# A change to a kernel

A Trainium2 kernel in raw Bass. Each change is traced through the code before it is run; then its result is given, and at the end why.

## The inputs

The reference program's inputs, by name, type and shape:

~~~text
x: float32 [8, 128, 512]
ctx_4096: float32 [8, 128, 512]
mask_1x1xSxS2_ff0: float32 [1, 1, 128, 128]
L0_xattn_Wq: float32 [512, 512]
L0_xattn_Wk: float32 [512, 128]
L0_xattn_Wv: float32 [512, 128]
L0_xattn_Wo: float32 [512, 512]
L0_ffn_W_base: float32 [512, 512]
L0_ffn_b_base: float32 [512]
L0_ffn_W_router: float32 [8, 512]
L0_ffn_A_stack: float32 [8, 16, 512]
L0_ffn_B_stack: float32 [8, 512, 16]
L1_xattn_Wq: float32 [512, 512]
L1_xattn_bq: float32 [512]
L1_xattn_Wk: float32 [512, 512]
L1_xattn_bk: float32 [512]
L1_xattn_Wv: float32 [512, 512]
L1_xattn_bv: float32 [512]
L1_xattn_interference: float32 [16, 4, 4]
L1_xattn_amp: float32 [1]
L1_xattn_Wo: float32 [512, 512]
L1_xattn_bo: float32 [512]
L1_ffn_W_base: float32 [512, 512]
L1_ffn_b_base: float32 [512]
L1_ffn_W_router: float32 [8, 512]
L1_ffn_b_router: float32 [8]
L1_ffn_lora_A: float32 [8, 512, 16]
L1_ffn_lora_B: float32 [8, 16, 512]
L2_ffn_w1: int32 [5504, 64]
L2_ffn_s1: float32 [11008]
L2_ffn_w2: int32 [5504, 64]
L2_ffn_s2: float32 [11008]
L2_ffn_w3: int32 [5504, 64]
L2_ffn_s3: float32 [11008]
L3_xattn_q_proj_w: float32 [4096, 512]
L3_xattn_k_proj_w: float32 [1024, 512]
L3_xattn_v_proj_w: float32 [1024, 512]
L3_xattn_o_proj_w: float32 [512, 4096]
L3_xattn_q_norm_w: float32 [128]
L3_xattn_k_norm_w: float32 [128]
L3_ffn_route_w: float32 [8, 512]
L3_ffn_A: float32 [8, 16, 512]
L3_ffn_Bw: float32 [8, 512, 16]
~~~

## The kernel

This version passes the check below. Parts that the changes do not touch are left out, as marked.

~~~python
from contextlib import ExitStack
import numpy as np
import concourse.bass as bass
from concourse import mybir
from concourse.alu_op_type import AluOpType as ALU
ACT = mybir.ActivationFunctionType
AX = mybir.AxisListType
F32 = mybir.dt.float32
F32R = mybir.dt.float32r
F16 = mybir.dt.float16
BF16 = mybir.dt.bfloat16
I32 = mybir.dt.int32
U32 = mybir.dt.uint32
P = 128
B = 8
D = 512
KC = D // P
TOK = B * P
HALF = TOK // 2
HB = B // 2
EPS = 1e-5
# ... lines 22 to 28 left out
def split_passes(nc, out, stationary, moving, first, last):
    for n, (s, m) in enumerate(PASSES):
        ins = nc.tensor.matmul(out, stationary[s], moving[m], start=first and n == 0, stop=last and n == 2)
    return ins
def fp(ap):
    return ap.bitcast(F32)
def load_inputs(nc, c, d):
    with ExitStack() as ctx:
        raw = ctx.enter_context(nc.sbuf_tensor("ctx_raw", [P, KC, TOK], F32))
        loaded = c.sem("in_loaded")
        ctx_loaded = c.sem("ctx_loaded")
        high = c.sem("ctx_high")
# ... lines 41 to 70 left out
    n.stats_done, n.mv_done, n.var_ready = c.sem(t + "stats_done"), c.sem(t + "mv_done"), c.sem(t + "var_ready")
# ... lines 72 to 92 left out
def norm_transpose(nc, c, d, t, xnT, bias=None):
# ... lines 94 to 161 left out
def small_head_attention(nc, c, d, layer, xnT):
# ... lines 163 to 168 left out
    SCALE = (8 if own_kv else 16) ** -0.5
    N = B * SG
    t = f"a{layer}_"
    with ExitStack() as ctx:
        def sb(name, shape, dt=F32):
            return ctx.enter_context(nc.sbuf_tensor(t + name, shape, dt))
        def pair(name, shape, dt=F32R):
            return sb(name + "_hi", shape, dt), sb(name + "_lo", shape, dt)
        def sem(name):
            return c.sem(t + name)
        kTm = pair("kTm", [P, MASKS, TOK])
        qT = pair("qT", [P, 4 if own_kv else 1, TOK])
        wq, wk, wv, wo = pair("wq", [P, KC, P]), pair("wk", [P, KC, P]), pair("wv", [P, KC, P]), pair("wo", [P, D])
# ... lines 182 to 195 left out
        prob = sb("prob", [P, 2, HALF])
        pT = pair("pT", [P, 2, HALF], F16)
        o_raw, o_inv, o_sb = sb("o_raw", [P, 2, P]), sb("o_inv", [P, 2, HEADS]), sb("o_sb", [P, 2, P])
        oT = pair("oT", [P, 2, P])
        once_loaded = sem("once_loaded")
# ... lines 201 to 208 left out
        m_full = sem("m_full")
        m_high = sem("m_high")
        m_free = sem("m_free")
# ... lines 212 to 215 left out
        s_free = sem("s_free")
        p_ready = sem("p_ready")
# ... lines 218 to 223 left out
        S, PT, OB, M = c.bank[0:2], c.bank[2:4], c.bank[4:6], c.bank[6:8]
# ... lines 225 to 227 left out
        order = (["fq", "fk", "fv", "fb"] if own_kv else []) + ["q0", "q1"] + (["k0", "k1", "v0", "v1"] if own_kv else [])
# ... lines 229 to 231 left out
        by_act = [x for x in order if x[0] != "o" and x != "fb"]
        assert len(ahead) % 2 == 0 and len(order) % 2 == 0
        def tile(g, name):
            return ahead.index(name) if name in ahead else g * len(order) + (len(ahead) + order.index(name))
        def high(g, name):
            return ahead.index(name) if name in ahead else g * len(by_act) + (len(ahead) + by_act.index(name))
        def bank_of(name):
            return M[(ahead.index(name) if name in ahead else order.index(name)) % 2]
# ... lines 240 to 270 left out
            def split(raw, parts, highs, done):
                one = c.ones[:, 0:1].broadcast_to([P, raw.shape[1]]) if raw.ndim == 2 else \
                    c.ones[:, 0:1].unsqueeze(2).broadcast_to([P, raw.shape[1], raw.shape[2]])
                nc.gpsimd.tensor_tensor(parts[0], raw, one, ALU.mult).then_inc(split_high, 1)
                pool.wait_ge(split_high, highs + 1)
                nc.gpsimd.tensor_tensor(parts[1], raw, fp(parts[0]), ALU.subtract).then_inc(done, 1)
# ... lines 277 to 315 left out
            def take(g, name):
                pe.wait_ge(m_free, tile(g, name) + 1)
                return bank_of(name)
            def transposed(g, name, w, rhs, half):
                bank = take(g, name)
                for k in range(KC):
                    ins = split_passes(nc, bank[:, :], [x[:, k, :] for x in w],
                                       [x[:, k, half * HALF:(half + 1) * HALF] for x in rhs], k == 0, k == KC - 1)
                ins.then_inc(m_full, 1)
# ... lines 325 to 478 left out
        def _(dve):
# ... lines 480 to 492 left out
            def values(g, half):
                dve.wait_ge(m_high, high(g, f"v{half}") + 1)
                for u in range(HB):
# ... lines 496 to 498 left out
                    if own_kv:
                        src = src.rearrange("p (h e m) -> p h m e", h=4, m=4)
                        first = first.rearrange("p (h m) e -> p h m e", h=4)
# ... lines 502 to 505 left out
                    ins = nc.vector.tensor_tensor(out, src, first, ALU.subtract)
# ... lines 507 to 520 left out
            with dve.Fori(0, KC) as g:
# ... lines 522 to 540 left out
                else:
                    for half in range(2):
                        dve.wait_ge(m_high, high(g, f"q{half}") + 1)
                        cols = slice(half * HALF, (half + 1) * HALF)
                        nc.vector.tensor_tensor(qT[1][:, 0, cols], bank_of(f"q{half}")[:, :], fp(qT[0][:, 0, cols]),
                                                ALU.subtract).then_inc(m_free, 1)
                for n in range(N + 5):
# ... lines 548 to 558 left out
                    if ends(n - 2) is not None:
# ... lines 560 to 562 left out
                        sums = OB[r][:, 0:HEADS * VW].rearrange("p (h w) -> p h w", w=VW)
# ... lines 564 to 567 left out
                        if own_kv:
                            out = o_sb[:, r, :].rearrange("p (h e m) -> p h m e", h=4, m=4)
                            raw = o_raw[:, r, :].rearrange("p (h m e) -> p h m e", h=4, m=4)
                            inv = o_inv[:, r, :].rearrange("p (h m) -> p h m", h=4).unsqueeze(3).broadcast_to([P, 4, 4, DV])
                        else:
                            out = o_sb[:, r, :].rearrange("p (h e) -> p h e", h=HEADS)
                            raw = o_raw[:, r, :].rearrange("p (h e) -> p h e", h=HEADS)
                            inv = o_inv[:, r, :].unsqueeze(2).broadcast_to([P, HEADS, DV])
# ... lines 576 to 588 left out
class Chain:
    def __init__(self, eng, sem, base):
        self.eng, self.sem, self.base, self.n = eng, sem, base, 0
    def __call__(self, ins):
        ins.then_inc(self.sem, 1)
        self.n += 1
        self.eng.wait_ge(self.sem, self.base + self.n)
def moe_ffn(nc, c, d, layer):
    W = HB
    base = layer != 3
# ... lines 599 to 601 left out
    with ExitStack() as ctx:
        def sb(name, shape, dt=F32):
            return ctx.enter_context(nc.sbuf_tensor(t + name, shape, dt))
        def pair(name, shape, dt=F32R):
            return sb(name + "_hi", shape, dt), sb(name + "_lo", shape, dt)
        def sem(name):
            return c.sem(t + name)
        n = layernorm_steps(nc, c, t, ctx, W)
        xnT = pair("xnT", [P, W, KC, P])
# ... lines 611 to 613 left out
        if base:
            w0_raw, w0 = sb("w0_raw", [P, KC, D]), pair("w0", [P, KC, D])
# ... lines 616 to 620 left out
        index, index_f = sb("index", [P, W, EXPERTS], U32), sb("index_f", [P, W, EXPERTS])
# ... lines 622 to 633 left out
        gap_ready, exp_ready = sem("gap_ready"), sem("exp_ready")
# ... lines 635 to 702 left out
        def _(dve):
# ... lines 704 to 713 left out
            with dve.Fori(0, B // W) as it:
# ... lines 715 to 720 left out
                for u in range(W):
                    dve.wait_ge(h_full, it * W + (u + 1))
                    if layer == 1:
                        ins = nc.vector.tensor_tensor(logits[:, u, :], c.bank[u][:, LR:NA], router_bias[:, :], ALU.add)
# ... lines 725 to 762 left out
                for u in range(W):
                    ins = nc.vector.tensor_tensor(hs[:, u, :].rearrange("p (e r) -> p e r", e=EXPERTS),
# ... lines 765 to 777 left out
def context_attention(nc, c, d):
    W = HB
    t = "a2_"
    with ExitStack() as ctx:
        def sb(name, shape, dt=F32):
            return ctx.enter_context(nc.sbuf_tensor(t + name, shape, dt))
        def pair(name, shape, dt=F32R):
            return sb(name + "_hi", shape, dt), sb(name + "_lo", shape, dt)
        def sem(name):
            return c.sem(t + name)
        n = layernorm_steps(nc, c, t, ctx, W)
        xnT = pair("xnT", [P, W, KC, P])
        raw = sb("raw", [P, W, D])
        cx = pair("cx", [P, W, D])
        minus_max, sums, inv = sb("minus_max", [P, W]), sb("sums", [P, W]), sb("inv", [P, W])
        prob = sb("prob", [P, W, P])
# ... lines 794 to 796 left out
        s_full, max_ready, p_ready, inv_ready = sem("s_full"), sem("max_ready"), sem("p_ready"), sem("inv_ready")
# ... lines 798 to 851 left out
        def _(dve):
            dve.sem_inc(added, W)
            with dve.Fori(0, B // W) as it:
# ... lines 855 to 872 left out
                for u in range(W):
                    dve.wait_ge(out_full, it * W + (u + 1))
                    xb = c.x[:, bass.ds(it * W + u, 1), :].rearrange("p a n -> p (a n)")
                    nc.vector.scalar_tensor_tensor(xb, c.bank[u][:, :], inv[:, u:u + 1], xb, ALU.mult, ALU.add).then_inc(added, 1)
def gated_ffn(nc, c, d, xnT):
    t = "f2_"
    with ExitStack() as ctx:
        def sb(name, shape, dt=F32):
            return ctx.enter_context(nc.sbuf_tensor(t + name, shape, dt))
        def pair(name, shape, dt=F32R):
            return sb(name + "_hi", shape, dt), sb(name + "_lo", shape, dt)
        def sem(name):
            return c.sem(t + name)
# ... lines 886 to 926 left out
        def _(pool):
            def scale(ch):
                pool.wait_ge(scales_loaded, ch * 96 + 96)
                for w in range(3):
                    pool.wait_ge(as_float, ch * 3 + (w + 1))
                    nc.gpsimd.tensor_tensor(weight[:, w, :], weight[:, w, :], scales[:, w, :], ALU.mult).then_inc(weight_ready, 1)
            def low(ch):
                for w in range(3):
# ... lines 935 to 938 left out
                    nc.gpsimd.tensor_tensor(parts[w][1][:, :], weight[:, w, :], fp(parts[w][0][:, :]),
                                            ALU.subtract).then_inc(w_low if w < 2 else w2_low, 1)
# ... lines 941 to 944 left out
        def _(pe):
            def chunk(ch):
                pe.wait_ge(w_low, ch * 2 + 2)
                for half in range(2):
                    pe.wait_ge(hidden_ready, ch * 2 + (half + 1))
                    for w in range(2):
                        for k in range(KC):
                            ins = split_passes(nc, UP[2 * half + w][:, :], [x[:, k * P:(k + 1) * P] for x in parts[w]],
                                               [x[:, k, half * HALF:(half + 1) * HALF] for x in xnT], k == 0, k == KC - 1)
                        ins.then_inc(up_full, 1)
                pe.wait_ge(w2_low, ch + 1)
                for b in range(B):
                    if b % HB == 0:
                        pe.wait_ge(h_low, ch * 2 + (b // HB + 1))
                    pe.wait_ge(added, ch * B + (b + 1))
                    split_passes(nc, OUT[b % 4][:, :], [x[:, b * P:(b + 1) * P] for x in hT], [x[:, :] for x in parts[2]],
                                 True, True).then_inc(out_full, 1)
            with pe.Fori(0, HCH) as ch:
                chunk(ch)
        @block.scalar
        def _(act):
            def high(ch, w):
                act.wait_ge(weight_ready, ch * 3 + (w + 1))
                nc.scalar.copy(parts[w][0][:, :], weight[:, w, :]).then_inc(w_high if w < 2 else w2_high, 1)
            def to_float(ch):
                for w in range(3):
                    act.wait_ge(unpacked, ch * 3 + (w + 1))
                    nc.scalar.copy(weight[:, w, :], packed[:, w, :]).then_inc(as_float, 1)
            def chunk(ch, more):
                if more:
# ... lines 975 to 977 left out
                for half in range(2):
# ... lines 979 to 981 left out
                    nc.scalar.copy(hT[0][:, half * HALF:(half + 1) * HALF], hidden[:, half, :]).then_inc(h_high, 1)
                if more:
                    act.wait_ge(up_full, ch * 4 + 4)
                    high(ch + 1, 0)
                    high(ch + 1, 1)
                    act.wait_ge(out_full, ch * B + B)
                    high(ch + 1, 2)
            to_float(0)
            high(0, 0)
            high(0, 1)
            high(0, 2)
            with act.Fori(0, LAST) as ch:
# ... lines 994 to 996 left out
        def _(dve):
            def unpack(ch):
                dve.wait_ge(packed_loaded, ch * 16 + 16)
                for w in range(3):
                    by = shifts[:, 0:1].broadcast_to([P, D]) if w < 2 else shifts[:, 1:1 + D]
# ... lines 1002 to 1005 left out
            def chunk(ch, more):
                if more:
                    unpack(ch + 1)
                for half in range(2):
                    dve.wait_ge(up_full, ch * 4 + (2 * half + 2))
                    dve.wait_ge(gate_ready, ch * 2 + (half + 1))
                    nc.vector.tensor_tensor(hidden[:, half, :], UP[2 * half + 1][:, :], gate[:, half, :], ALU.mult).then_inc(hidden_ready, 1)
                    dve.wait_ge(h_high, ch * 2 + (half + 1))
                    cols = slice(half * HALF, (half + 1) * HALF)
                    nc.vector.tensor_tensor(hT[1][:, cols], hidden[:, half, :], fp(hT[0][:, cols]), ALU.subtract).then_inc(h_low, 1)
                for b in range(B):
                    dve.wait_ge(out_full, ch * B + (b + 1))
                    nc.vector.tensor_tensor(c.x[:, b, :], OUT[b % 4][:, :], c.x[:, b, :], ALU.add).then_inc(added, 1)
            dve.sem_inc(hidden_ready, 2)
            dve.sem_inc(added, 4)
            dve.wait_ge(shifts_loaded, 16)
            unpack(0)
# ... lines 1023 to 1034 stand in the diff
        def pair(name, shape, dt=F32R):
            return sb(name + "_hi", shape, dt), sb(name + "_lo", shape, dt)
# ... lines 1037 to 1051 stand in the diff
        minus_max, sums, inv = sb("minus_max", [P, 3, H]), sb("sums", [P, 3, H]), sb("inv", [P, 3, H])
        prob = sb("prob", [P, 3, H, P])
        pT = pair("pT", [P, HALF])
        oT = pair("oT", [P, H, P])
        once_loaded = sem("once_loaded")
# ... lines 1057 to 1068 stand in the diff
        max_ready, exp_ready, inv_ready = sem("max_ready"), sem("exp_ready"), sem("inv_ready")
# ... lines 1070 to 1090 stand in the diff
            sp.dma_start(norms[:, :], d["L3_norms"]).then_inc(once_loaded, 16)
            sp.dma_start(mask[:, :], d["mask"]).then_inc(once_loaded, 16)
            def load(g, name, width):
                sp.dma_start(raw[:, 0:width], d[name][bass.ds(g, 1)].rearrange("a p n -> (a p) n")).then_inc(raw_loaded, 16)
            load(0, "L3_wkv", 2 * D)
            sp.wait_ge(raw_split, 1)
            load(0, "L3_wq", 4 * D)
            sp.wait_ge(raw_split, 2)
            load(0, "L3_wo", 4 * D)
            with sp.Fori(1, G) as g:
                sp.wait_ge(raw_split, g * 3)
                load(g, "L3_wkv", 2 * D)
                sp.wait_ge(raw_split, g * 3 + 1)
                load(g, "L3_wq", 4 * D)
                sp.wait_ge(raw_split, g * 3 + 2)
# ... lines 1106 to 1196 stand in the diff
                        ins.then_inc(s_full, 1)
                    if 0 <= n - 4 < N:
# ... lines 1199 to 1208 stand in the diff
                        pe.wait_ge(pT_low, g * N + (b + 1))
                        split_passes(nc, OB[b % 2][:, :], [x[:, b, :] for x in v], [x[:, :] for x in pT], True, True).then_inc(o_full, 1)
                    if 0 <= n - 2 < N:
                        b = n - 2
                        pe.wait_ge(p_ready, g * N + (b + 1))
# ... lines 1214 to 1245 stand in the diff
                            ins = nc.scalar.activation(prob[:, n % 3, h, :], prob[:, n % 3, h, :], ACT.Exp,
                                                       bias=minus_max[:, n % 3, h:h + 1], accum_out=sums[:, n % 3, h:h + 1])
                        ins.then_inc(exp_ready, 1)
                    if 0 <= n - 2 < N:
                        b = n - 2
                        act.wait_ge(pT_full, g * N + (b + 1))
                        nc.scalar.copy(pT[0][:, :], PT[b % 2][:, :]).then_inc(pT_high, 1)
                    if 0 <= n - 3 < N:
# ... lines 1254 to 1324 stand in the diff
                        nc.vector.tensor_tensor(pT[1][:, :], PT[b % 2][:, :], fp(pT[0][:, :]), ALU.subtract).then_inc(pT_low, 1)
                    if 0 <= n - 3 < N:
                        b = n - 3
                        dve.wait_ge(o_high, g * N + (b + 1))
                        nc.vector.tensor_tensor(oT[1][:, :, :], OB[b % 2][:, :].rearrange("p (h t) -> p h t", h=H),
# ... lines 1330 to 1337 stand in the diff
        in_use = []
        def new_semaphore(name):
            in_use.append(nc.alloc_semaphore(name))
            return in_use[-1]
        def clear_semaphores():
            nc.clear_and_free_semaphores(in_use)
            in_use.clear()
            nc.all_engine_barrier()
        c.sem = new_semaphore
        c.x = ctx.enter_context(nc.sbuf_tensor("x", [P, B, D], F32))
        c.ctxT = [ctx.enter_context(nc.sbuf_tensor(f"ctxT_{n}", [P, KC, TOK], F32R)) for n in ("hi", "lo")]
        c.consts = ctx.enter_context(nc.sbuf_tensor("consts_sb", [P, CONSTS], F32))
        c.ones = ctx.enter_context(nc.sbuf_tensor("ones", [P, P], F32))
        c.scratch = ctx.enter_context(nc.sbuf_tensor("scratch", [P, 1], F32))
        c.minus_half = ctx.enter_context(nc.sbuf_tensor("minus_half", [P, 40], F32))
        c.ident = c.consts[:, IDENT:IDENT + P]
        c.bank = [ctx.enter_context(nc.psum_tensor(f"bank{n}", [P, HALF], F32)) for n in range(8)]
        load_inputs(nc, c, d)
        def with_xnT(t, body, bias=None):
            with ExitStack() as inner:
                xnT = [inner.enter_context(nc.sbuf_tensor(f"{t}_{n}", [P, KC, TOK], F32R)) for n in ("xnT_hi", "xnT_lo")]
                norm_transpose(nc, c, d, t + "_", xnT, bias)
                body(xnT)
        steps = [
            lambda: with_xnT("n0", lambda xnT: small_head_attention(nc, c, d, 0, xnT)),
            lambda: moe_ffn(nc, c, d, 0),
            lambda: with_xnT("n1", lambda xnT: small_head_attention(nc, c, d, 1, xnT), "L1_bo"),
            lambda: moe_ffn(nc, c, d, 1),
            lambda: context_attention(nc, c, d),
            lambda: with_xnT("n2", lambda xnT: gated_ffn(nc, c, d, xnT)),
            lambda: with_xnT("n3", lambda xnT: wide_head_attention(nc, c, d, xnT)),
            lambda: moe_ffn(nc, c, d, 3),
        ]
        for n, step in enumerate(steps):
# ... lines 1372 to 1375 left out
def layouts(a):
# ... lines 1377 to 1381 left out
    o["ctxT"] = rows(ctx.transpose(2, 0, 1).reshape(D, TOK))
# ... lines 1383 to 1391 left out
    inter = np.broadcast_to(f["L1_xattn_interference"].reshape(KC, 4, 1, 4, 4), (KC, 4, 8, 4, 4))
    o["L1_inter"] = inter.reshape(KC, P, 4).transpose(1, 0, 2)
    o["L1_amp"] = np.broadcast_to(f["L1_xattn_amp"].reshape(1, 1), (P, 1))
# ... lines 1395 to 1423 left out
    wq = f["L3_xattn_q_proj_w"].reshape(8, 4 * P, KC, P).transpose(0, 3, 2, 1)
    o["L3_wq"] = wq.reshape(8, P, 4 * D)
    wkv = [f[f"L3_xattn_{n}_proj_w"].reshape(8, P, KC, P).transpose(0, 3, 2, 1).reshape(8, P, D) for n in "kv"]
# ... lines 1427 to 1440 left out
~~~

## The check

Each version is built for the chip and then run in the instruction-level simulator with its race detector on. The run must end, and the outputs must be finite and agree with the reference within bounds. A version can fail by a data race, a semaphore race, a deadlock, NaN or inf, wrong values, a read of memory that it has not written, or a refusal by the build. The simulator fills memory that was never written with NaN and refuses most reads of bytes that still belong to an earlier tile.

## Change 1, to the kernel above

~~~diff
--- before.py
+++ after.py
@@ -1023,12 +1023,44 @@
             with dve.Fori(0, LAST) as ch:
                 chunk(ch, True)
             chunk(LAST, False)
+class Place:
+    def __init__(self, base, names):
+        self.base, self.names = base, names
+    def __call__(self, name):
+        return self.base + self.names.index(name)
 def wide_head_attention(nc, c, d, xnT):
     G, H = 8, 4
     t = "a3_"
-    SCALE = P ** -0.5
     N = B
-    LAGS = 5
+    TICKS = N + 5
+    LATE = {0: ["q10"], 1: ["q11"], 2: ["q12", "s10"], 3: ["q13", "s11"]}
+    EARLY = {8: ["k0", "k1"], 9: ["sk0", "v0", "sk1", "v1"], 10: ["q00", "w0", "q01"],
+             11: ["r0", "q02", "s00"], 12: ["r1", "q03", "w1", "s01"]}
+    early = [x for n in sorted(EARLY) for x in EARLY[n]]
+    body = []
+    for n in range(TICKS):
+        body += [f"o{n - 4}"] if 0 <= n - 4 < N else []
+        body += LATE.get(n, []) + EARLY.get(n, [])
+    assert len(early) % 2 == 0 and len(body) % 2 == 0
+    def by_act(names):
+        return [x for x in names if x[0] in "kqw"]
+    def squares(names):
+        return [x for x in names if x[0] in "kq"]
+    class Where:
+        def __init__(self, g):
+            first = g is None
+            names = early if first else body
+            def base(f):
+                return 0 if first else g * len(f(body)) + len(f(early))
+            self.tile = Place(base(list), names)
+            self.high = Place(base(by_act), by_act(names))
+            self.square = Place(base(squares), squares(names))
+            self.names = names
+        def bank(self, name):
+            return M[self.names.index(name) % 2]
+        def ring(self, name):
+            return squares(self.names).index(name) % 2
+    M = c.bank[6:8]
     with ExitStack() as ctx:
         def sb(name, shape, dt=F32):
             return ctx.enter_context(nc.sbuf_tensor(t + name, shape, dt))
@@ -1037,15 +1069,15 @@
         def sem(name):
             return c.sem(t + name)
         raw = sb("raw", [P, 4 * D])
-        wq, wo = pair("wq", [P, KC, H * P]), pair("wo", [P, H, D])
-        wkv = pair("wkv", [P, 2 * KC, P])
+        wq, wo = pair("wq", [P, KC * H * P]), pair("wo", [P, H * D])
+        wkv = pair("wkv", [P, 2 * KC * P])
         norms = sb("norms", [P, 2])
         mask = sb("mask", [P, P])
         square = sb("square", [P, 2, HALF])
         qT = pair("qT", [P, H, TOK])
         kT = pair("kT", [P, TOK])
         v = pair("v", [P, B, P])
-        held = sb("held", [P, TOK])
+        held_k, held_v = sb("held_k", [P, TOK]), sb("held_v", [P, TOK])
         diag = sb("diag", [P, HB, P])
         var_q, rq = sb("var_q", [P, B, H]), sb("rq", [P, B, H])
         var_k, rk = sb("var_k", [P, B]), sb("rk", [P, B])
@@ -1057,12 +1089,11 @@
         raw_loaded = sem("raw_loaded")
         raw_high = sem("raw_high")
         raw_split = sem("raw_split")
-        m_full, m_high = sem("m_full"), sem("m_high")
+        m_full = sem("m_full")
+        m_high = sem("m_high")
         m_free = sem("m_free")
-        ss_done = sem("ss_done")
-        var_ready = sem("var_ready")
-        rms_ready = sem("rms_ready")
-        rq_ready, diag_ready = sem("rq_ready"), sem("diag_ready")
+        rk_ready, rq_ready = sem("rk_ready"), sem("rq_ready")
+        diag_ready = sem("diag_ready")
         k_high, k_low = sem("k_high"), sem("k_low")
         s_full = sem("s_full")
         s_free = sem("s_free")
@@ -1070,21 +1101,7 @@
         p_ready = sem("p_ready")
         pT_full, pT_high, pT_low = sem("pT_full"), sem("pT_high"), sem("pT_low")
         o_full, o_high, o_low = sem("o_full"), sem("o_high"), sem("o_low")
-        S, PT, OB, M = c.bank[0:2], c.bank[2:4], c.bank[4:6], c.bank[6:8]
-        order = ["v0", "v1", "w0", "w1", "k0", "k1"] + [f"q{h}{a}" for h in range(2) for a in range(H)] + ["r0", "r1"]
-        order += [f"o{b}" for b in range(B)]
-        by_act = [x for x in order if x[0] in "wkq"]
-        squares = [x for x in order if x[0] in "kq"]
-        USES = 2 + N
-        assert len(order) % 2 == 0 and len(squares) % 2 == 0
-        def tile(g, name):
-            return g * len(order) + order.index(name)
-        def high(g, name):
-            return g * len(by_act) + by_act.index(name)
-        def squared(g, name):
-            return g * len(squares) + squares.index(name)
-        def bank_of(name):
-            return M[order.index(name) % 2]
+        S, PT, OB = c.bank[0:2], c.bank[2:4], c.bank[4:6]
         block = ctx.enter_context(nc.Block())
         @block.sync
         def _(sp):
@@ -1106,91 +1123,110 @@
                 load(g, "L3_wo", 4 * D)
         @block.gpsimd
         def _(pool):
-            def split(g, n, w, width):
-                pool.wait_ge(raw_loaded, g * 48 + (n * 16 + 16))
-                nc.gpsimd.tensor_tensor(w[0], raw[:, 0:width], c.ones[:, 0:1].broadcast_to([P, width]), ALU.mult).then_inc(raw_high, 1)
-                pool.wait_ge(raw_high, g * 3 + (n + 1))
-                nc.gpsimd.tensor_tensor(w[1], raw[:, 0:width], fp(w[0]), ALU.subtract).then_inc(raw_split, 1)
-            def flat(w):
-                return [x[:, :, :].rearrange("p a n -> p (a n)") for x in w]
-            def split_kv_q(g):
-                split(g, 0, flat(wkv), 2 * D)
-                split(g, 1, flat(wq), 4 * D)
-            def group(g):
-                split(g, 2, flat(wo), 4 * D)
-                pool.wait_ge(var_ready, g * 2 + 1)
-                nc.gpsimd.tensor_tensor(rk[:, :], var_k[:, :], c.minus_half[:, 0:B], ALU.pow).then_inc(rms_ready, 1)
-                pool.wait_ge(var_ready, g * 2 + 2)
-                nc.gpsimd.tensor_tensor(rq[:, :, :].rearrange("p b h -> p (b h)"), var_q[:, :, :].rearrange("p b h -> p (b h)"),
-                                        c.minus_half[:, 0:B * H], ALU.pow).then_inc(rms_ready, 1)
-                for b in range(B):
-                    pool.wait_ge(inv_ready, g * N + (b + 1))
-                    pool.wait_ge(exp_ready, g * N + (b + 1))
-                    nc.gpsimd.tensor_tensor(prob[:, b % 3, :, :], prob[:, b % 3, :, :],
-                                            inv[:, b % 3, :].unsqueeze(2).broadcast_to([P, H, P]), ALU.mult).then_inc(p_ready, 1)
-            split_kv_q(0)
-            group(0)
-            with pool.Fori(1, G) as g:
-                pool.wait_ge(m_free, tile(g - 1, f"o{B - 1}") + 3)
-                split_kv_q(g)
-                group(g)
+            def split(g, slab, piece):
+                w, first, pieces = ((wkv, 0, 2), (wq, 2, 4), (wo, 6, 4))[slab]
+                cols = slice(piece * D, (piece + 1) * D)
+                if piece == 0:
+                    pool.wait_ge(raw_loaded, g * 48 + (slab * 16 + 16))
+                nc.gpsimd.tensor_tensor(w[0][:, cols], raw[:, cols], c.ones[:, 0:1].broadcast_to([P, D]), ALU.mult).then_inc(raw_high, 1)
+                pool.wait_ge(raw_high, g * 10 + (first + piece + 1))
+                ins = nc.gpsimd.tensor_tensor(w[1][:, cols], raw[:, cols], fp(w[0][:, cols]), ALU.subtract)
+                if piece == pieces - 1:
+                    ins.then_inc(raw_split, 1)
+            def factors(g, w, name):
+                if name[:2] == "sk":
+                    half = int(name[2])
+                    cols = slice(half * HB, (half + 1) * HB)
+                    pool.wait_ge(m_free, w.tile(name) + 3)
+                    nc.gpsimd.tensor_tensor(rk[:, cols], var_k[:, cols], c.minus_half[:, 0:HB], ALU.pow).then_inc(rk_ready, 1)
+                elif name[0] == "s":
+                    half, j = int(name[1]), int(name[2])
+                    part = slice(half * HB, (half + 1) * HB), slice(2 * j, 2 * j + 2)
+                    pool.wait_ge(m_free, w.tile(name) + 3)
+                    nc.gpsimd.tensor_tensor(rq[:, part[0], part[1]], var_q[:, part[0], part[1]],
+                                            c.minus_half[:, 0:2 * HB].rearrange("p (b a) -> p b a", b=HB), ALU.pow).then_inc(rq_ready, 1)
+            def attention(g, w, more):
+                work = {0: [(2, 0), (2, 1)], 1: [(2, 2)], 2: [(2, 3)]}
+                if more:
+                    work |= {5: [(0, 0), (0, 1)], 6: [(1, 0)], 7: [(1, 1)], 8: [(1, 2)], 9: [(1, 3)]}
+                for n in range(TICKS):
+                    if 0 <= n - 1 < N:
+                        b = n - 1
+                        pool.wait_ge(inv_ready, g * N + (b + 1))
+                        nc.gpsimd.tensor_tensor(prob[:, b % 3, :, :], prob[:, b % 3, :, :],
+                                                inv[:, b % 3, :].unsqueeze(2).broadcast_to([P, H, P]), ALU.mult).then_inc(p_ready, 1)
+                    for name in LATE.get(n, []):
+                        factors(g, w, name)
+                    for slab, piece in work.get(n, []):
+                        if (slab, piece) == (2, 0):
+                            pool.wait_ge(m_free, w.tile.base + 2)
+                        if (slab, piece) == (1, 0):
+                            pool.wait_ge(m_free, w.tile("q13") + 3)
+                        split(g if slab == 2 else g + 1, slab, piece)
+                    if more:
+                        for name in EARLY.get(n, []):
+                            factors(g + 1, w, name)
+            for piece in range(2):
+                split(0, 0, piece)
+            for piece in range(4):
+                split(0, 1, piece)
+            for name in early:
+                factors(0, Where(None), name)
+            with pool.Fori(0, G - 1) as g:
+                attention(g, Where(g), True)
+            attention(G - 1, Where(G - 1), False)
         @block.tensor
         def _(pe):
-            def take(g, name):
-                pe.wait_ge(m_free, tile(g, name) + 1)
-                return bank_of(name)
-            def transposed(g, name, w, rhs, half):
-                bank = take(g, name)
+            def project(w, name, weights, rhs, half):
+                bank = w.bank(name)
                 for k in range(KC):
-                    ins = split_passes(nc, bank[:, :], [x[k] for x in w], [x[:, k, half * HALF:(half + 1) * HALF] for x in rhs],
+                    ins = split_passes(nc, bank[:, :], [x[k] for x in weights], [x[:, k, half * HALF:(half + 1) * HALF] for x in rhs],
                                        k == 0, k == KC - 1)
                 ins.then_inc(m_full, 1)
-            def sums_of_squares(g, name):
-                half = int(name[1])
-                pe.wait_ge(m_high, high(g, name) + 1)
-                for u in range(HB):
-                    b = half * HB + u
-                    out = S[0][:, b:b + 1] if name[0] == "k" else S[1][:, b * H + int(name[2]):b * H + int(name[2]) + 1]
-                    ins = nc.tensor.matmul(out, square[:, squares.index(name) % 2, u * P:(u + 1) * P], c.ones[:, 0:1],
-                                           start=True, stop=True)
-                ins.then_inc(ss_done, 1)
-            pe.wait_ge(once_loaded, 32)
-            with pe.Fori(0, G) as g:
-                pe.wait_ge(raw_split, g * 3 + 1)
-                for half in range(2):
-                    transposed(g, f"v{half}", [[x[:, KC + k, :] for k in range(KC)] for x in wkv], c.ctxT, half)
-                for half in range(2):
-                    bank = take(g, f"w{half}")
-                    pe.wait_ge(m_free, tile(g, f"v{half}") + 3)
+            def tile(g, w, name):
+                pe.wait_ge(m_free, w.tile(name) + 1)
+                bank = w.bank(name)
+                kind, half = name[0], int(name[-1] if name[:2] == "sk" else name[1])
+                if kind in "kv":
+                    if name == "k0":
+                        pe.wait_ge(raw_split, g * 3 + 1)
+                    o = 0 if kind == "k" else KC
+                    project(w, name, [[x[:, (o + k) * P:(o + k + 1) * P] for k in range(KC)] for x in wkv], c.ctxT, half)
+                elif kind == "q":
+                    if name == "q00":
+                        pe.wait_ge(raw_split, g * 3 + 2)
+                    a = int(name[2])
+                    project(w, name, [[x[:, (k * H + a) * P:(k * H + a + 1) * P] for k in range(KC)] for x in wq], xnT, half)
+                elif kind == "w":
+                    pe.wait_ge(m_free, w.tile(f"v{half}") + 3)
                     for u in range(HB):
                         b = half * HB + u
-                        ins = nc.tensor.transpose(bank[:, u * P:(u + 1) * P], held[:, b * P:(b + 1) * P], c.ident)
+                        ins = nc.tensor.transpose(bank[:, u * P:(u + 1) * P], held_v[:, b * P:(b + 1) * P], c.ident)
                     ins.then_inc(m_full, 1)
-                for half in range(2):
-                    transposed(g, f"k{half}", [[x[:, k, :] for k in range(KC)] for x in wkv], c.ctxT, half)
-                pe.wait_ge(raw_split, g * 3 + 2)
-                pe.wait_ge(s_free, g * USES + 1)
-                before = ["k0", "k1"]
-                for half in range(2):
-                    for a in range(H):
-                        transposed(g, f"q{half}{a}", [[x[:, k, a * P:(a + 1) * P] for k in range(KC)] for x in wq], xnT, half)
-                        name = before.pop(0)
-                        sums_of_squares(g, name)
-                        before.append(f"q{half}{a}")
-                for name in before:
-                    sums_of_squares(g, name)
-                for half in range(2):
-                    bank = take(g, f"r{half}")
+                elif kind == "r":
                     pe.wait_ge(diag_ready, g * 2 + (half + 1))
                     nc.tensor.matmul(bank[:, :], c.ones[:, :], diag[:, :, :].rearrange("p a n -> p (a n)"),
                                      start=True, stop=True).then_inc(m_full, 1)
-                for n in range(N + LAGS):
+                else:
+                    of = [f"k{half}"] if name[:2] == "sk" else [f"q{half}{2 * int(name[2]) + i}" for i in range(2)]
+                    pe.wait_ge(m_high, w.high(of[-1]) + 1)
+                    for i, q in enumerate(of):
+                        for u in range(HB):
+                            col = u * len(of) + i
+                            ins = nc.tensor.matmul(bank[:, col:col + 1], square[:, w.ring(q), u * P:(u + 1) * P], c.ones[:, 0:1],
+                                                   start=True, stop=True)
+                    ins.then_inc(m_full, 1)
+            def attention(g, w, more):
+                for n in range(TICKS):
                     if n < N:
-                        if n == 0:
+                        b = n
+                        if b == 0:
                             pe.wait_ge(k_low, g * 2 + 2)
-                            pe.wait_ge(m_free, tile(g, "q13") + 3)
-                        pe.wait_ge(s_free, g * USES + (n + 3))
-                        tok = slice(n * P, (n + 1) * P)
+                            pe.wait_ge(m_free, w.tile.base + 2)
+                        if b == HB:
+                            pe.wait_ge(m_free, w.tile("q13") + 3)
+                        pe.wait_ge(s_free, g * N + (n + 1))
+                        tok = slice(b * P, (b + 1) * P)
                         for h in range(H):
                             ins = split_passes(nc, S[n % 2][:, h * P:(h + 1) * P], [x[:, h, tok] for x in qT], [x[:, tok] for x in kT],
                                                True, True)
@@ -1199,10 +1235,11 @@
                         b = n - 4
                         if b == 0:
                             pe.wait_ge(raw_split, g * 3 + 3)
-                        bank = take(g, f"o{b}")
+                        pe.wait_ge(m_free, w.tile(f"o{b}") + 1)
                         pe.wait_ge(o_low, g * N + (b + 1))
                         for h in range(H):
-                            ins = split_passes(nc, bank[:, :], [x[:, h, :] for x in oT], [x[:, h, :] for x in wo], h == 0, h == H - 1)
+                            ins = split_passes(nc, w.bank(f"o{b}")[:, :], [x[:, h, :] for x in oT],
+                                               [x[:, h * D:(h + 1) * D] for x in wo], h == 0, h == H - 1)
                         ins.then_inc(m_full, 1)
                     if 0 <= n - 3 < N:
                         b = n - 3
@@ -1214,32 +1251,41 @@
                         for h in range(H):
                             ins = nc.tensor.transpose(PT[b % 2][:, h * P:(h + 1) * P], prob[:, b % 3, h, :], c.ident)
                         ins.then_inc(pT_full, 1)
+                    for name in LATE.get(n, []):
+                        tile(g, w, name)
+                    if more:
+                        for name in EARLY.get(n, []):
+                            tile(g + 1, w, name)
+            pe.wait_ge(once_loaded, 32)
+            for name in early:
+                tile(0, Where(None), name)
+            with pe.Fori(0, G - 1) as g:
+                attention(g, Where(g), True)
+            attention(G - 1, Where(G - 1), False)
         @block.scalar
         def _(act):
-            def copy_and_square(g, name, out, factor):
-                half = int(name[1])
-                act.wait_ge(m_full, tile(g, name) + 1)
-                if out is not None:
-                    nc.scalar.activation(out, bank_of(name)[:, :], ACT.Copy, scale=factor)
-                act.wait_ge(ss_done, squared(g, name) + 1)
-                nc.scalar.activation(square[:, squares.index(name) % 2, :], bank_of(name)[:, :], ACT.Square).then_inc(m_high, 1)
-            act.sem_inc(ss_done, 2)
-            act.wait_ge(once_loaded, 32)
-            with act.Fori(0, G) as g:
-                for half in range(2):
-                    act.wait_ge(m_full, tile(g, f"w{half}") + 1)
-                    nc.scalar.copy(v[0][:, half * HB:(half + 1) * HB, :], bank_of(f"w{half}")[:, :]
-                                   .rearrange("p (b n) -> p b n", b=HB)).then_inc(m_high, 1)
-                for half in range(2):
-                    copy_and_square(g, f"k{half}", None, None)
-                for half in range(2):
-                    for a in range(H):
-                        copy_and_square(g, f"q{half}{a}", qT[0][:, a, half * HALF:(half + 1) * HALF], norms[:, 0:1])
-                for half in range(2):
-                    act.wait_ge(m_free, tile(g, f"r{half}") + 3)
+            def tile(g, w, name):
+                kind, half = name[0], int(name[1]) if name[:2] != "sk" else 0
+                bank = w.bank(name)
+                if kind == "w":
+                    act.wait_ge(m_full, w.tile(name) + 1)
+                    nc.scalar.copy(v[0][:, half * HB:(half + 1) * HB, :], bank[:, :].rearrange("p (b n) -> p b n", b=HB)).then_inc(m_high, 1)
+                elif kind in "kq":
+                    act.wait_ge(m_full, w.tile(name) + 1)
+                    if kind == "q":
+                        nc.scalar.activation(qT[0][:, int(name[2]), half * HALF:(half + 1) * HALF], bank[:, :], ACT.Copy, scale=norms[:, 0:1])
+                    before = {"k0": "s11", "q00": "sk1", "q02": "s00", "q12": "s10"}.get(name)
+                    if name == "q10":
+                        act.wait_ge(m_full, w.tile.base)
+                    elif before in w.names:
+                        act.wait_ge(m_full, w.tile(before) + 1)
+                    nc.scalar.activation(square[:, w.ring(name), :], bank[:, :], ACT.Square).then_inc(m_high, 1)
+                elif kind == "r":
+                    act.wait_ge(m_free, w.tile(name) + 3)
                     cols = slice(half * HALF, (half + 1) * HALF)
-                    nc.scalar.copy(kT[0][:, cols], held[:, cols]).then_inc(k_high, 1)
-                for n in range(N + LAGS):
+                    nc.scalar.copy(kT[0][:, cols], held_k[:, cols]).then_inc(k_high, 1)
+            def attention(g, w, more):
+                for n in range(TICKS):
                     if n < N:
                         act.wait_ge(max_ready, g * N + (n + 1))
                         for h in range(H):
@@ -1254,71 +1300,83 @@
                         b = n - 3
                         act.wait_ge(o_full, g * N + (b + 1))
                         nc.scalar.copy(oT[0][:, :, :], OB[b % 2][:, :].rearrange("p (h t) -> p h t", h=H)).then_inc(o_high, 1)
+                    for name in LATE.get(n, []):
+                        tile(g, w, name)
+                    if more:
+                        for name in EARLY.get(n, []):
+                            tile(g + 1, w, name)
+            act.wait_ge(once_loaded, 32)
+            for name in early:
+                tile(0, Where(None), name)
+            with act.Fori(0, G - 1) as g:
+                attention(g, Where(g), True)
+            attention(G - 1, Where(G - 1), False)
         @block.vector
         def _(dve):
-            dve.sem_inc(m_free, 2)
-            dve.sem_inc(s_free, 2)
-            dve.wait_ge(once_loaded, 32)
-            with dve.Fori(0, G) as g:
-                for half in range(2):
-                    dve.wait_ge(m_full, tile(g, f"v{half}") + 1)
-                    nc.vector.tensor_copy(held[:, half * HALF:(half + 1) * HALF], bank_of(f"v{half}")[:, :]).then_inc(m_free, 1)
-                for half in range(2):
-                    dve.wait_ge(m_high, high(g, f"w{half}") + 1)
+            def diagonal(half):
+                nc.vector.tensor_tensor(diag[:, :, :], c.ident.unsqueeze(1).broadcast_to([P, HB, P]),
+                                        rk[:, half * HB:(half + 1) * HB].unsqueeze(2).broadcast_to([P, HB, P]),
+                                        ALU.mult).then_inc(diag_ready, 1)
+            def key_low(g, half):
+                cols = slice(half * HALF, (half + 1) * HALF)
+                dve.wait_ge(k_high, g * 2 + (half + 1))
+                nc.vector.tensor_tensor(kT[1][:, cols], held_k[:, cols], fp(kT[0][:, cols]), ALU.subtract).then_inc(k_low, 1)
+            def tile(g, w, name):
+                bank = w.bank(name)
+                if name[:2] == "sk":
+                    half = int(name[2])
+                    dve.wait_ge(m_full, w.tile(name) + 1)
+                    nc.vector.tensor_scalar(var_k[:, half * HB:(half + 1) * HB], bank[:, 0:HB], 1.0 / P, EPS,
+                                            ALU.mult, ALU.add).then_inc(m_free, 1)
+                    return
+                kind, half = name[0], int(name[1])
+                cols = slice(half * HALF, (half + 1) * HALF)
+                if kind == "s":
+                    j = int(name[2])
+                    dve.wait_ge(m_full, w.tile(name) + 1)
+                    nc.vector.tensor_scalar(var_q[:, half * HB:(half + 1) * HB, 2 * j:2 * j + 2],
+                                            bank[:, 0:2 * HB].rearrange("p (b a) -> p b a", a=2), P * EPS, None,
+                                            ALU.add).then_inc(m_free, 1)
+                    if half == 0:
+                        key_low(g, j)
+                elif kind == "v":
+                    dve.wait_ge(m_full, w.tile(name) + 1)
+                    nc.vector.tensor_copy(held_v[:, cols], bank[:, :]).then_inc(m_free, 1)
+                elif kind == "w":
                     part = slice(half * HB, (half + 1) * HB)
-                    nc.vector.tensor_tensor(v[1][:, part, :], bank_of(f"w{half}")[:, :].rearrange("p (b n) -> p b n", b=HB),
-                                            fp(v[0][:, part, :]), ALU.subtract).then_inc(m_free, 1)
-                for half in range(2):
-                    dve.wait_ge(m_high, high(g, f"k{half}") + 1)
-                    nc.vector.tensor_scalar(held[:, half * HALF:(half + 1) * HALF], bank_of(f"k{half}")[:, :], norms[:, 1:2], None,
-                                            ALU.mult).then_inc(m_free, 1)
-                for half in range(2):
-                    for a in range(H):
-                        name = f"q{half}{a}"
-                        cols = slice(half * HALF, (half + 1) * HALF)
-                        dve.wait_ge(m_high, high(g, name) + 1)
-                        nc.vector.scalar_tensor_tensor(qT[1][:, a, cols], bank_of(name)[:, :], norms[:, 0:1], fp(qT[0][:, a, cols]),
-                                                       ALU.mult, ALU.subtract).then_inc(m_free, 1)
-                        if name == "q01":
-                            dve.wait_ge(ss_done, squared(g, "k1") + 3)
-                            nc.vector.tensor_scalar(var_k[:, :], S[0][:, 0:B], 1.0 / P, EPS, ALU.mult, ALU.add).then_inc(var_ready, 1)
-                        if name == "q10":
-                            dve.wait_ge(rms_ready, g * 2 + 1)
-                            nc.vector.tensor_tensor(diag[:, :, :], c.ident.unsqueeze(1).broadcast_to([P, HB, P]),
-                                                    rk[:, 0:HB].unsqueeze(2).broadcast_to([P, HB, P]), ALU.mult).then_inc(diag_ready, 1)
-                dve.wait_ge(ss_done, squared(g, "q13") + 3)
-                nc.vector.tensor_scalar(var_q[:, :, :].rearrange("p b h -> p (b h)"), S[1][:, 0:B * H], 1.0 / P, EPS,
-                                        ALU.mult, ALU.add).then_inc(var_ready, 1)
-                dve.wait_ge(var_ready, g * 2 + 2)
-                dve.sem_inc(s_free, 2)
-                for half in range(2):
-                    dve.wait_ge(m_full, tile(g, f"r{half}") + 1)
+                    dve.wait_ge(m_high, w.high(name) + 1)
+                    nc.vector.tensor_tensor(v[1][:, part, :], bank[:, :].rearrange("p (b n) -> p b n", b=HB), fp(v[0][:, part, :]),
+                                            ALU.subtract).then_inc(m_free, 1)
+                elif kind == "k":
+                    dve.wait_ge(m_high, w.high(name) + 1)
+                    nc.vector.tensor_scalar(held_k[:, cols], bank[:, :], norms[:, 1:2], None, ALU.mult).then_inc(m_free, 1)
+                elif kind == "q":
+                    a = int(name[2])
+                    dve.wait_ge(m_high, w.high(name) + 1)
+                    nc.vector.scalar_tensor_tensor(qT[1][:, a, cols], bank[:, :], norms[:, 0:1], fp(qT[0][:, a, cols]),
+                                                   ALU.mult, ALU.subtract).then_inc(m_free, 1)
+                    if name == "q00":
+                        dve.wait_ge(rk_ready, g * 2 + 1)
+                        diagonal(0)
+                elif kind == "r":
+                    dve.wait_ge(m_full, w.tile(name) + 1)
                     if half == 0:
-                        nc.vector.tensor_tensor(diag[:, :, :], c.ident.unsqueeze(1).broadcast_to([P, HB, P]),
-                                                rk[:, HB:B].unsqueeze(2).broadcast_to([P, HB, P]), ALU.mult).then_inc(diag_ready, 1)
-                    cols = slice(half * HALF, (half + 1) * HALF)
-                    nc.vector.tensor_tensor(held[:, cols], bank_of(f"r{half}")[:, :], held[:, cols], ALU.mult).then_inc(m_free, 1)
-                for half in range(2):
-                    cols = slice(half * HALF, (half + 1) * HALF)
-                    dve.wait_ge(k_high, g * 2 + (half + 1))
-                    nc.vector.tensor_tensor(kT[1][:, cols], held[:, cols], fp(kT[0][:, cols]), ALU.subtract).then_inc(k_low, 1)
-                dve.wait_ge(rms_ready, g * 2 + 2)
-                nc.vector.tensor_scalar(rq[:, :, :], rq[:, :, :], SCALE, None, ALU.mult).then_inc(rq_ready, 1)
-                dve.wait_ge(rq_ready, g + 1)
-                for n in range(N + LAGS):
+                        dve.wait_ge(rk_ready, g * 2 + 2)
+                        diagonal(1)
+                    nc.vector.tensor_tensor(held_k[:, cols], bank[:, :], held_k[:, cols], ALU.mult).then_inc(m_free, 1)
+            def attention(g, w, more):
+                for n in range(TICKS):
                     if n < N:
                         r = n % 3
+                        if n % HB == 0:
+                            dve.wait_ge(rq_ready, g * 4 + (2 * (n // HB) + 2))
                         dve.wait_ge(s_full, g * N + (n + 1))
                         for h in range(H):
                             ins = nc.vector.scalar_tensor_tensor(prob[:, r, h, :], S[n % 2][:, h * P:(h + 1) * P], rq[:, n, h:h + 1],
                                                                  mask[:, :], ALU.mult, ALU.add)
                         ins.then_inc(s_free, 1)
-                        dve.wait_ge(s_free, g * USES + (n + 5))
+                        dve.wait_ge(s_free, g * N + (n + 3))
                         nc.vector.tensor_reduce(minus_max[:, r, :], prob[:, r, :, :], AX.X, ALU.max, negate=True).then_inc(max_ready, 1)
-                    if 0 <= n - 1 < N:
-                        r = (n - 1) % 3
-                        dve.wait_ge(exp_ready, g * N + n)
-                        nc.vector.reciprocal(inv[:, r, :], sums[:, r, :]).then_inc(inv_ready, 1)
                     if 0 <= n - 2 < N:
                         b = n - 2
                         dve.wait_ge(pT_high, g * N + (b + 1))
@@ -1330,8 +1388,24 @@
                                                 fp(oT[0][:, :, :]), ALU.subtract).then_inc(o_low, 1)
                     if 0 <= n - 4 < N:
                         b = n - 4
-                        dve.wait_ge(m_full, tile(g, f"o{b}") + 1)
-                        nc.vector.tensor_tensor(c.x[:, b, :], bank_of(f"o{b}")[:, :], c.x[:, b, :], ALU.add).then_inc(m_free, 1)
+                        dve.wait_ge(m_full, w.tile(f"o{b}") + 1)
+                        nc.vector.tensor_tensor(c.x[:, b, :], w.bank(f"o{b}")[:, :], c.x[:, b, :], ALU.add).then_inc(m_free, 1)
+                    if n < N:
+                        dve.wait_ge(exp_ready, g * N + (n + 1))
+                        nc.vector.reciprocal(inv[:, n % 3, :], sums[:, n % 3, :]).then_inc(inv_ready, 1)
+                    for name in LATE.get(n, []):
+                        tile(g, w, name)
+                    if more:
+                        for name in EARLY.get(n, []):
+                            tile(g + 1, w, name)
+            dve.sem_inc(m_free, 2)
+            dve.sem_inc(s_free, 2)
+            dve.wait_ge(once_loaded, 32)
+            for name in early:
+                tile(0, Where(None), name)
+            with dve.Fori(0, G - 1) as g:
+                attention(g, Where(g), True)
+            attention(G - 1, Where(G - 1), False)
 def build(nc, d, upto=range(8)):
     with ExitStack() as ctx:
         c = Chip()
~~~

### Trace

1. Hunks in order.
 - Head: `Place`, `Where`, LATE/EARLY lists, `M` moved up, `SCALE` and `LAGS` removed.
 - Buffers: wq, wo, wkv flattened; `held` becomes held_k and held_v.
 - Semaphores: ss_done, var_ready, rms_ready dropped; rk_ready added; rq_ready moves to Pool.
 - Pool: split by 512-column pieces, `factors`, a ticked `attention`.
 - PE: sums of squares move from banks S to banks M; the next group's tiles go into ticks 8 to 12.
 - ACT: `copy_and_square` becomes `tile` with waits on m_full.
 - DVE: `tile`, `key_low`, `diagonal`; reciprocal moved into tick n; the last group is peeled with `more=False`.

2. Tile lists. `early` is k0 k1 sk0 v0 sk1 v1 q00 w0 q01 r0 q02 s00 r1 q03 w1 s01, 16 names. `body` is q10 0, q11 1, q12 2, s10 3, q13 4, s11 5, o0 to o3 6 to 9, o4 10, k0 11, k1 12, o5 13, sk0 14, v0 15, sk1 16, v1 17, o6 18, q00 19, w0 20, q01 21, o7 22, r0 23, q02 24, s00 25, r1 26, q03 27, w1 28, s01 29: 30 names. Both are even, so bank parity holds across groups. The base is `g * 30 + 16`.

3. Space. `held` doubles, by 4096 bytes. Per partition: ctxT 32768, x 16384, xnT 32768, ones 512, raw 8192, wq 16384, wo 16384, wkv 8192, mask 512, square 4096, qT 32768, kT 8192, v 8192, both helds 8192, diag 2048, prob 6144, pT 4096, oT 4096, together 209920. The identity and small tensors add about 1150, making about 211070 against the about 208 KiB that the Trainium skill's SBUF page leaves usable. The rest of CONSTS is not printed, so no refusal can be shown.

4. First trips of the early phase. DVE puts m_free at 2. Tile t waits `w.tile(name) + 1`, so t-1 tiles must be freed. sk0 (2) needs m_free 3, after k0, and m_high 1. Does the square ring lose data? It holds k0 0, k1 1, q00 0, q01 1, q02 0, q03 1. q00 waits for sk1 in m_full, which covers both k reads. q02 waits for s00, whose number 11 follows q02's 10. Does PE reach s00 without q02 being freed? s00 needs m_free 12, meaning tiles 0 to 9 freed, and m_high of q01. So it does, and there is no cycle.

5. Key path. DVE at q00 waits rk_ready 1; Pool's sk0 waits m_free 5, three freed tiles, all earlier in DVE's order. diagonal(1) rewrites diag only after m_full of r0; the next diagonal(0) comes after m_full of r1. ACT r0 waits m_free `tile + 3`, after DVE scaled held_k; key_low(0) at s00 waits k_high 1, which ACT gives before q02. It closes in both halves.

6. Factors. sums plus `P * EPS` to the power -0.5 equals the old rms factor times P ** -0.5, so the dropped SCALE is absorbed. rq_ready gains four per group in the order s00, s01, s10, s11; DVE waits `g * 4 + 2` at n=0 and `+ 4` at n=4. s11 is freed by DVE in tick 3, before that wait. Besides that freeing of s11, Pool's tick 3 needs only inv_ready 3, given in tick 2.

7. Weight slabs. wo's first piece waits m_free base+2, so the former o7 is over. wq waits for q13 freed. wkv at tick 5 follows inv_ready 5 of the group, which DVE gives long after the old v1. raw_high counts 2+4+4 per group against `g * 10`; raw_split stays three per group, as SP expects. Pool's pieces use the same partitions throughout, and the high part is waited on through raw_high.

8. Overlap of groups. kT is rewritten at tick 11 and qT half 0 at tick 10; scores end at tick 7, and ACT has passed max_ready 8 by then. Half 1 of qT is written in ticks 0 to 3; PE holds b=4 until m_free of q13. v high is rewritten at tick 10 for w0. Its last reader is the o_full product of b=7, on PE at tick 10. PE issues `n - 3` before the EARLY tiles, and matmuls complete in program order, so m_full of w0 that ACT awaits covers that read.

9. The middle trip g=3. base is 106. o5 is 119 and needs m_free 120. Before it come 106 earlier tiles, q10 to o4 (11), and k0, k1 (2): 2 + 119 = 121 at most, and 120 once k0 is freed. It runs because `if more:` issues k0 and k1 in tick 8.

10. The last trip: `attention(G - 1, Where(G - 1), False)`. Does `Where(7)` number the tiles without the next group's? Its names are `body`, all 30, with base 226. At tick 8 PE issues o4 (number 236) and skips k0 and k1. At tick 9 it executes `pe.wait_ge(m_free, w.tile(f"o{b}") + 1)` for o5: 226 + 13 + 1 = 240.

11. What can m_free reach? The start gives 2. Each tile gives exactly one DVE increment: 226 for earlier tiles, then q10, q11, q12, s10, q13, s11 (6) and o0 to o4 (5). That is 2 + 226 + 11 = 239. The next increment would come from o5 itself. DVE waits `m_full` 240 for o5, while m_full stands at 237. No Pool or ACT instruction increments either semaphore, and no `sem_inc` stands before the peeled call to account for the skipped tiles. PE stops at 240 for ever, DVE behind it.

12. Does the earlier part of the last group run? o0 needs 226+7 = 233 with 2+226+6 = 234 available at most, and o4 needs 237 against 238. So the stall lies exactly at o5, b=5. Pool's `work` for the last group touches only wo, so nothing there releases it.

13. Weighing. The ring order, diag, and group overlaps close by quoted waits. The space total is narrow but undecided. The hang in the last group follows from the counts on every schedule: 240 wanted, 239 the most available. The forecast is a deadlock.

Verdict before the run: it deadlocks (chance of passing: 3 in 100).

### Result

The version deadlocked.

~~~text
DeadlockException: Deadlock detected!
simulate(): machine quiescent with 14 timeline(s) still parked — deadlock:
  Core 0: PE waits for DVE, DVE waits for ACT, ACT waits for PE.
  The program has branches, so an instruction said to be still to come may never run.
  Core 0: PE is stuck at I-7511 (EventSemaphore, just before kernel.py:31): a3_m_free (Sem114) is 239 and must be >= 240. DVE I-8307 (TensorTensor, kernel.py:1392) would add 1, but comes 2 instructions after I-8303, where DVE is 
~~~

## Trying a fix

Steps 10 and 11 found this: `a3_m_free` is 239 and PE needs 240, because `Where(7)` counts the skipped k0 and k1 ahead of o5. The last group needs its own list without the `early` names, which also corrects o6, o7 and DVE's `m_full` waits.

~~~diff
--- before.py
+++ after.py
@@ -1061,4 +1061,8 @@
         def ring(self, name):
             return squares(self.names).index(name) % 2
+    def last_group():
+        w = Where(G - 1)
+        w.names = w.tile.names = [x for x in body if x not in early]
+        return w
     M = c.bank[6:8]
     with ExitStack() as ctx:
@@ -1175,5 +1179,5 @@
             with pool.Fori(0, G - 1) as g:
                 attention(g, Where(g), True)
-            attention(G - 1, Where(G - 1), False)
+            attention(G - 1, last_group(), False)
         @block.tensor
         def _(pe):
@@ -1262,5 +1266,5 @@
             with pe.Fori(0, G - 1) as g:
                 attention(g, Where(g), True)
-            attention(G - 1, Where(G - 1), False)
+            attention(G - 1, last_group(), False)
         @block.scalar
         def _(act):
@@ -1311,5 +1315,5 @@
             with act.Fori(0, G - 1) as g:
                 attention(g, Where(g), True)
-            attention(G - 1, Where(G - 1), False)
+            attention(G - 1, last_group(), False)
         @block.vector
         def _(dve):
@@ -1406,5 +1410,5 @@
             with dve.Fori(0, G - 1) as g:
                 attention(g, Where(g), True)
-            attention(G - 1, Where(G - 1), False)
+            attention(G - 1, last_group(), False)
 def build(nc, d, upto=range(8)):
     with ExitStack() as ctx:
~~~

The last list has 14 names at base 226, which still counts full bodies. o5 becomes tile 237, so PE wants 238 and 239 is available; o7 wants 240 after o5 is freed. Banks still alternate, and o5 follows o3 in its bank. The `high` and ring numbers of q10 to q13 stay. No buffer or semaphore is added. Wrong values at the end, hidden by the hang, are the remaining risk, and a small one. Chance of passing: 91 in 100.

The patched version passed the check.

The run confirms the new tile numbers: the last group ends and its outputs agree. The patched version was not run on a chip. This cures the fault, since the list now holds what that group issues; the lower thresholds of `o5` to `o7` still wait until the earlier tile in the same bank is freed, and the overlap of the earlier groups stays. `w.high` still holds the full list, which is harmless while `q10` to `q13` come first in it; a later name used there would need the same filter.

## Why change 1 failed

A threshold taken from a position in a list counts every earlier name in the list: unless each is issued, or an increment such as a `sem_inc` accounts for the skipped ones, it can ask for more than the semaphore reaches. Before the change, `Fori(0, G)` issued all of `order` in each trip, so no position could run ahead of the counts. The change put `EARLY` names between the `o` names, then skipped them under `if more:`. By the code's counts a chip would hang as well (not run).

The trace in hindsight. Steps 10 and 11 decided it.

Step 11 is false in one place: "DVE waits `m_full` 240 for o5". The message has DVE waiting for ACT. In tick 9 PE would issue the transposes for b=7 only after the `o5` block, so ACT waits at `pT_full` and DVE at `pT_high`, before it comes to the `m_full` wait. The figure 237 for `m_full` is right.

The doubt of step 3, left open because the rest of CONSTS is not printed, is settled: the build went through. The trace named no second fault, and the patched version's run showed none.

To carry over. When a software-pipelined loop is peeled and its last trip skips the next trip's work, recount each semaphore threshold taken from a position in the full list, starting with the first item that stands after a skipped one.
